# A change to a kernel

A Trainium2 kernel in raw Bass. Each change is traced through the code before it is run; then its result is given, and at the end why.

## The inputs

From the reference program:

~~~python
kernel_name = 'mk_gnn_preln_d4_gnn_r16_4f8170'
~~~

The reference program's inputs, by name, type and shape:

~~~text
x: float32 [625, 512]
src: int32 [20000]
dst: int32 [20000]
edge_attr_4: float32 [20000, 4]
edge_attr_64: float32 [20000, 64]
edge_attr_8: float32 [20000, 8]
edge_type_8: int32 [20000]
edge_weight: float32 [20000]
L0_gnn_W: float32 [512, 1024]
L0_gnn_b: float32 [512]
L1_gnn_basis0: float32 [4, 512, 512]
L1_gnn_comp0: float32 [8, 4]
L1_gnn_bias0: float32 [512]
L1_gnn_loop0: float32 [512, 512]
L1_gnn_basis1: float32 [4, 512, 512]
L1_gnn_comp1: float32 [8, 4]
L1_gnn_bias1: float32 [512]
L1_gnn_loop1: float32 [512, 512]
L2_gnn_W_up0: float32 [128, 128]
L2_gnn_W_up1: float32 [128, 128]
L2_gnn_W_mlp1: float32 [8, 64]
L2_gnn_W_mlp2: float32 [64, 64]
L2_gnn_W_mlp3: float32 [64, 64]
L2_gnn_W_mlp4: float32 [64, 512]
L2_gnn_W_out0: float32 [256, 128]
L2_gnn_W_out1: float32 [256, 128]
L3_gnn_W1: float32 [1088, 512]
L3_gnn_b1: float32 [512]
L3_gnn_W2: float32 [512, 512]
L3_gnn_b2: float32 [512]
L3_gnn_W3: float32 [1024, 512]
L3_gnn_b3: float32 [512]
L3_gnn_W4: float32 [512, 512]
L3_gnn_b4: float32 [512]
L3_gnn_gamma: float32 [512]
L3_gnn_beta: float32 [512]
~~~

## The kernel

This version passes the check below. Parts that the changes do not touch are left out, as marked.

~~~python
import numpy as np
import concourse.bass as bass
from concourse import mybir
from contextlib import ExitStack
FP32 = mybir.dt.float32
BF16 = mybir.dt.bfloat16
FP16 = mybir.dt.float16
I32 = mybir.dt.int32
U32 = mybir.dt.uint32
ALU = mybir.AluOpType
ACT = mybir.ActivationFunctionType
AX = mybir.AxisListType
P = 128
NODES, D, EDGES = 625, 512, 20000
NB, BN = 5, 125
# ... lines 16 to 18 left out
SG = TG * P
TH = TG // 2
HG = TH * P
RING = 4
NH = (EDGES + NB * (HG - 1)) // HG
NG = -(-NH // 2)
NH = 2 * NG
NT = NG * TG
RECORD = 80
A64, A8, SMALL, SRC, DST = 0, 64, 72, 77, 78
Y, WEIGHT = 0, 4
RELS, BASES = 8, 4
MUL, HID = 128, 64
CELL = 16
BUCKETS = NB * (P // CELL)
# ... lines 34 to 40 left out
BESIDE = (58, 72)
BATCH = 8
PW = NB * P
COEFS = 2 * BASES
# ... lines 45 to 51 stand in the diff
class Program:
    def __init__(self, nc, args, out):
        self.nc, self.inp, self.out = nc, args, out
        self.keep = ExitStack()
    def sb(self, name, shape, dt=FP32, ctx=None):
        return (ctx or self.keep).enter_context(self.nc.sbuf_tensor(name, shape, dt))
def constants(pg):
    nc = pg.nc
    pg.iota_free = pg.sb("iota_free", [P, P])
    pg.iota_src = pg.sb("iota_src", [P, PW], FP16)
    pg.iota_lane = pg.sb("iota_lane", [P, PT], BF16)
    pg.iota16 = pg.sb("iota16", [P, P], BF16)
    pg.lane_no = pg.sb("lane_no", [P, 1])
    pg.ident = pg.sb("ident", [P, P])
    pg.ones = pg.sb("ones", [P, P])
# ... lines 67 to 73 stand in the diff
    pg.src_row = pg.sb("src_row", [P, NT], U32)
    pg.dst_in_block = pg.sb("dst_in_block", [P, NT])
    pg.block_of_tile = pg.sb("block_of_tile", [P, NT])
    pg.block_of_half = pg.sb("block_of_half", [1, NH], I32)
    pg.slot_row = pg.sb("slot_row", [EP, EC], U32)
    pg.x = pg.sb("x", [BN, NB, D])
    pg.x_stats = pg.sb("x_stats", [BN, NB, 6])
    pg.h_room = pg.sb("h", [P, NB, D])
    pg.h = pg.h_room[0:BN, :, :]
    pg.hT = pg.sb("hT", [P, D // P, NODES])
    pg.iota_twice = pg.hT[:, :, :].rearrange("p f n -> p (f n)")[:, PT:2 * PT].bitcast(BF16)\
        .rearrange("p (t j) -> p t j", j=2)
    pg.sorted = nc.dram_tensor("sorted_records", [NT * P, RECORD], FP32).ap()
    pg.pair_keep, pg.pair_once = ExitStack(), ExitStack()
    pg.pairs = pg.sb("pairs", [P, NB, COEFS + 1, PW], ctx=pg.pair_keep)
    pg.edge_record = pg.sb("edge_record", [P, LANDED, RECORD], ctx=pg.pair_keep)
    pg.last_ends = pg.sb("last_ends", [EP, EARLY - FIRST, 2], ctx=pg.pair_keep)
    pg.pair_src = pg.sb("pair_src", [P, PT], ctx=pg.pair_once)
    pg.pair_cell = pg.sb("pair_cell", [P, PT, CELL], BF16, pg.pair_once)
    pg.pair_high = pg.sb("pair_high", [P, PT, COEFS + 1], BF16, pg.pair_once)
    pg.pair_rest = pg.sb("pair_rest", [P, PT, COEFS], FP16, pg.pair_once)
    pg.pair_lane = pg.sb("pair_lane", [EP, EC], BF16, pg.pair_once)
    pg.pair_tile = pg.sb("pair_tile", [EP, EC], BF16, pg.pair_once)
    pg.key_part = pg.sb("key_part", [EP, 2, EC], FP16, pg.pair_once)
    pg.weight_part = pg.sb("weight_part", [EP, 3, EC], ctx=pg.pair_once)
    pg.weight_16 = pg.sb("edge_weight_16", [EP, 2, EC], BF16, pg.pair_once)
    pg.late_ends = pg.sb("late_ends", [EP, FIRST, 2], ctx=pg.pair_once)
    pg.column_of_item = pg.sb("column_of_item", [1, NI], I32, pg.pair_once)
    room = pg.pairs[:, :, :, :].rearrange("p s n d -> p (s n d)")
    late, rank, empty = (EC - EARLY) * RECORD, EC * BUCKETS, NT * RECORD // 5
    pg.late_record = room[0:EP, 0:late].rearrange("p (j r) -> p j r", r=RECORD)
    pg.bucket_rank = room[0:EP, late:late + rank].rearrange("p (b j) -> p b j", j=EC)
    pg.blank = room[:, late + rank:late + rank + empty]
    halves = room[0:EP, late + rank + empty:late + rank + empty + rank].bitcast(BF16)
    pg.first_in_row = halves[:, 0:rank].rearrange("p (b j) -> p b j", j=EC)
    pg.bucket_mine = halves[:, rank:2 * rank].rearrange("p (b j) -> p b j", j=EC)
    used = late + rank + empty + rank
    pg.bucket_slot = room[0:EP, used:used + rank].rearrange("p (b j) -> p b j", b=BUCKETS)
    pg.emptied = pg.keep.enter_context(nc.semaphore("emptied"))
    pg.x_in = pg.keep.enter_context(nc.semaphore("x_in"))
    pg.record_in = pg.keep.enter_context(nc.semaphore("late_record_in"))
    pg.scattered = pg.keep.enter_context(nc.semaphore("record_scattered"))
    pg.late_scattered = pg.keep.enter_context(nc.semaphore("late_record_scattered"))
    pg.arrived = [pg.keep.enter_context(nc.semaphore(f"arrived{b}")) for b in range(RING * TG)]
    pg.landed = [0] * (RING * TG)
    with nc.semaphore("filled") as filled, nc.Block() as block:
        @block.gpsimd
        def _(pool):
# ... lines 122 to 125 left out
            nc.gpsimd.iota(pg.iota_src[:, :], [[BN, NB], [1, P]], base=0, channel_multiplier=0,
                           allow_small_or_imprecise_dtypes=True)
            nc.gpsimd.iota(pg.iota16[:, :], [[1, P]], base=0, channel_multiplier=0,
# ... lines 129 to 135 stand in the diff
            nc.gpsimd.memset(pg.ident[:, :], 0.0).then_inc(filled, 1)
            nc.gpsimd.memset(pg.ones[:, :], 1.0).then_inc(filled, 1)
            pool.wait_ge(filled, 2)
# ... lines 139 to 142 left out
            nc.gpsimd.affine_select(out=pg.before[:, :], in_=pg.ones[:, :], compare_op=ALU.is_gt, fill=0.0,
                                    base=0, pattern=[[1, P]], channel_multiplier=-1)
def place_edges(pg):
    nc = pg.nc
    with ExitStack() as ctx:
# ... lines 148 to 158 left out
        total = pg.sb("total", [P, BUCKETS], ctx=ctx)
# ... lines 160 to 207 left out
        def _(pool):
# ... lines 209 to 226 left out
            for n in range(2):
                pool.wait_ge(sem["weight_part"], n + 1)
                rest = weight if n == 0 else pg.weight_part[:, 2, :]
# ... lines 230 to 271 left out
            def link(ins):
                done[0] += 1
                ins.then_inc(sem["chain"], 1)
                dve.wait_ge(sem["chain"], done[0])
# ... lines 276 to 374 left out
def order_pairs(pg):
    nc = pg.nc
    names_ps = pg.pair_once.enter_context(nc.psum_tensor("pair_names_ps", [P, 512], FP32))
    pg.names = names_ps[:, :].bitcast(BF16)[:, 0:PW]
    x_mv = pg.sb("x_mv", [BN, NB, 2], ctx=pg.pair_once)
    x_sd = pg.sb("x_sd", [BN, NB], ctx=pg.pair_once)
    pg.x_rs = pg.sb("x_rs", [BN, NB], ctx=pg.pair_once)
    pg.x_nmr = pg.sb("x_nmr", [BN, NB], ctx=pg.pair_once)
    with ExitStack() as ctx:
# ... lines 384 to 406 left out
        pg.minus_src = room_T[:, PT * COEFS:PT * (COEFS + 1)]
# ... lines 408 to 413 left out
        RELS_IN_ORDER = (6, 7, 0, 1, 2, 3, 4, 5)
# ... lines 415 to 417 left out
        lanes_hot, keys_hot, weights_hot, rests_hot, free, zeroed, placed, comp_in, chain = (
            ctx.enter_context(nc.semaphore(n)) for n in (
                "pair_lanes_hot", "pair_keys_hot", "pair_weights_hot", "pair_rests_hot", "pair_hot_free", "pair_zeroed", "pair_placed",
                "pair_comp_in", "pair_chain"))
# ... lines 422 to 428 left out
        x_chain, x_var, x_root = (ctx.enter_context(nc.semaphore(f"x_{n}")) for n in ("chain", "var", "root"))
# ... lines 430 to 521 left out
            def link(ins):
                done[0] += 1
                ins.then_inc(chain, 1)
                dve.wait_ge(chain, done[0])
# ... lines 526 to 634 left out
        last = pg.nc.scalar.copy(pg.edge_record[0:EP, begin:begin + ends.shape[1], column], ends[:, :, n])
# ... lines 636 to 643 left out
        rest = pg.sb("cell_rest", [P, 2, 2, COEFS, CELL], FP16, ctx)
        ps = [ctx.enter_context(nc.psum_tensor(f"pairs_ps{h}", [P, 6, 256], FP32)) for h in range(2)]
        names = pg.names
        first_hot, off_made, second_hot, cells_made, used, added = (
            ctx.enter_context(nc.semaphore(f"pairs_{n}"))
            for n in ("first_hot", "off_made", "second_hot", "cells_made", "used", "added"))
# ... lines 650 to 740 left out
def gather_sems(pg, ctx, tag, ring=2):
# ... lines 742 to 744 left out
    sems["before"] = list(pg.landed)
# ... lines 746 to 748 left out
def normalize(pg, tag, columns=None, sp_work=None, pool_work=None, pe_work=None, halves=False, room=None, stats=None):
# ... lines 750 to 754 left out
        mv = pg.sb(f"{tag}_mv", [BN, NB, 2], ctx=ctx)
        sd = pg.sb(f"{tag}_sd", [BN, NB], ctx=ctx)
        rs = pg.sb(f"{tag}_rs", [BN, NB], ctx=ctx)
        nmr = pg.sb(f"{tag}_nmr", [BN, NB], ctx=ctx)
        ps = [ctx.enter_context(nc.psum_tensor(f"{tag}_ps{i}", [P, D // P, P], FP32)) for i in range(2)]
        chain, var, root, scaled, normed, turned, high_made, taken = (
            ctx.enter_context(nc.semaphore(f"{tag}_{n}"))
            for n in ("chain", "var", "root", "scaled", "normed", "turned", "high_made", "taken"))
# ... lines 763 to 834 left out
def accumulate(nc, out, pairs):
    for n, (lhsT, rhs) in enumerate(pairs):
        last = nc.tensor.matmul(out, lhsT, rhs, start=(n == 0), stop=(n == len(pairs) - 1))
    return last
def nodes_of(b):
    return slice(b * BN, (b + 1) * BN)
# ... lines 841 to 843 left out
UT = 2 * TG
class ConvLoad:
    def __init__(self, pg, ctx):
        self.full = pg.sb("conv_w", [P, 4, D], ctx=ctx)
        self.w_in, self.w_split = (ctx.enter_context(pg.nc.semaphore(f"conv_{n}")) for n in ("w_in", "w_split"))
# ... lines 849 to 855 left out
        self.bias = pg.sb("conv_bias", [BN, CONVS, D], ctx=ctx)
# ... lines 857 to 887 left out
        bias = pg.sb("bias0", [BN, D], ctx=ctx)
        total = pg.sb("total0", [BN, D], ctx=ctx)
        totalT = pg.sb("total0T", [P, 2, 4, BN], BF16, ctx)
        count = pg.sb("count0", [BN, NB], ctx=ctx)
        share = pg.sb("share0", [BN, NB], ctx=ctx)
        count_ps = ctx.enter_context(nc.psum_tensor("count_ps", [P, D], FP32))
        bias_in, counted, made, scaled, turned, high, low, out_made, added, biased, split, chain = (
            ctx.enter_context(nc.semaphore(f"first_{n}")) for n in (
                "bias_in", "counted", "made", "scaled", "turned", "high", "low", "out_made", "added", "biased",
                "split", "chain"))
# ... lines 898 to 906 left out
        turn_ps = [ctx.enter_context(nc.psum_tensor(f"mean_turn{n}", [P, 4, P], FP32)) for n in range(2)]
        out_ps = [ctx.enter_context(nc.psum_tensor(f"first_out{n}", [P, D], FP32)) for n in range(2)]
# ... lines 909 to 1010 left out
            def link(ins):
                done[0] += 1
                ins.then_inc(chain, 1)
                dve.wait_ge(chain, done[0])
# ... lines 1015 to 1058 left out
def relation_conv(pg, c, room, stats):
# ... lines 1060 to 1062 left out
    CU = LANDED // (2 * UT)
# ... lines 1064 to 1161 left out
            def turn(u):
                pe.wait_ge(low_made, u + 1)
                if u >= 1:
                    pe.wait_ge(turned_taken, u)
                for t in range(UT):
                    last = nc.tensor.transpose(halves_ps[:, t * P:(t + 1) * P],
                                               parts[:, t, :, :].rearrange("p n a -> p (n a)"), pg.ident16[:, :])
                last.then_inc(turned_made, 1)
# ... lines 1170 to 1217 left out
            def take(u):
                act.wait_ge(turned_made, u + 1)
                if u >= 1:
                    act.wait_ge(stored, 16 * u)
                nc.scalar.copy(turned[:, :], halves_ps[:, :]).then_inc(turned_taken, 1)
# ... lines 1223 to 1253 left out
            def link(ins):
                done[0] += 1
                ins.then_inc(chain, 1)
                dve.wait_ge(chain, done[0])
# ... lines 1258 to 1334 left out
def message_pass(pg, tag, tableU, total, room, later):
# ... lines 1336 to 1339 left out
    with ExitStack() as ctx:
# ... lines 1341 to 1358 left out
        factor_ps = ctx.enter_context(nc.psum_tensor("u_factor_ps", [P, 512], FP32))
# ... lines 1360 to 1369 left out
        def upper(x):
            return x.bitcast(BF16)[..., 1::2]
# ... lines 1372 to 1450 left out
            def scatter(g, h, k):
                t = g * TG + k
                if k % TH == 0 and g >= 1:
                    pe.wait_ge(summed, 2 * (g - 1) + k // TH + 1)
                if k == 0:
                    pe.wait_ge(hot_ready, g + 1)
                pe.wait_ge(msg_dve, t + 1 + TG)
                pe.wait_ge(msg_act, t + 1)
                nc.tensor.matmul(sum_ps[k // TH][0:BN, 0:D], hot[:, g % HOTS * TG + k, :], msg[:, k, 0:D],
                                 start=(k % TH == 0), stop=(k % TH == TH - 1))
                nc.tensor.matmul(sum_ps[k // TH][0:BN, D:M], hot[:, g % HOTS * TG + k, :], msg[:, k, D:M],
                                 start=(k % TH == 0), stop=(k % TH == TH - 1)).then_inc(scattered, 1)
# ... lines 1463 to 1479 left out
        def _(act):
# ... lines 1481 to 1485 left out
            def vector_paths(g, h, k):
                t = g * TG + k
                act.wait_ge(t12_ready, t + 1)
                for m, at in enumerate((0, 2, 3, 4)):
                    of = slice(MUL, 2 * MUL) if m else slice(0, MUL)
                    last = nc.scalar.activation(msg[:, k, at * MUL:(at + 1) * MUL], t12[:, k % 2, of], ACT.Copy,
                                                scale=pg.record[:, bass.ds(t, 1), Y + m])
# ... lines 1493 to 1513 left out
        def _(dve):
# ... lines 1515 to 1527 left out
            def turn(g, r, k):
                for b in (r * TG + k, r * TG + k + 1):
                    dve.wait_ge(sems["arrived"][b], sems["before"][b] + g // RING * 16 + 16)
                nc.vector.tensor_tensor(
                    turned[:, k:k + 2, :, :],
                    got[:, r * TG + k:r * TG + k + 2, MUL:D].rearrange("p k (m u) -> p k m u", m=3),
                    factors[:, g * TG + k:g * TG + k + 2, :].rearrange("p k (m a) -> p k m a", a=1)
                    .broadcast_to([P, 2, 3, MUL]), ALU.mult).then_inc(turned_made, 1)
# ... lines 1536 to 1573 left out
            dve.sem_inc(sems["gather_free"], RING * TG)
            dve.sem_inc(msg_dve, TG)
            dve.sem_inc(scattered, 2 * TG)
# ... lines 1577 to 1579 left out
            nc.vector.tensor_tensor(w4_parts[:, :, 1, :], w4[:, :, :], w4_parts[:, :, 0, :],
                                    ALU.subtract).then_inc(parts_made, 1)
            dve.wait_ge(held, 1)
            hot_group(0)
            hid3_low_part(0, 0)
            for k in (0, 2):
# ... lines 1586 to 1592 stand in the diff
    bias2 = later.bias2
    got, sems, attr_in = gathers.got, gathers.sems, gathers.attr_in
    attrT, dst_all = gathers.attrT, gathers.dst_all
    with ExitStack() as ctx:
        hot = pg.sb("e_hot", [P, 2 * TG, P], BF16, ctx)
        hotT = pg.sb("e_hotT", [BN, 2, SG], BF16, ctx)
        off_lane = pg.sb("e_off_lane", [BN, 2, SG], BF16, ctx)
        offs_made = ctx.enter_context(nc.semaphore("e_offs_made"))
        first = pg.sb("e_first", [P, 2, 4, SG], ctx=ctx)
        first_low = pg.sb("e_first_low", [P, 2, 4, SG], BF16, ctx)
        msg_low = pg.sb("e_msg_low", [P, 2, 2, D], BF16, ctx)
# ... lines 1604 to 1619 stand in the diff
        def steps(eng, body):
            def group(g, r, at):
                for u in range(2):
                    body(2 * g + u, g, r, u, at)
            group_by_group(eng, group)
        def ahead_of(at):
            return at + 2 < NG
        @block.sync
        def _(sp):
            def attributes(g, h):
                sp.wait_ge(pre_ready, 2 * g - 2 + 2 * RING)
                gathers.attributes(pg, sp, g, h)
# ... lines 1632 to 1634 left out
            for i in range(len(loads)):
# ... lines 1636 to 1638 left out
                for to, src in loads[i]:
                    sp.dma_start(to, src).then_inc(later.tail_in, 16)
            with sp.Fori(len(loads), NG // 2) as i:
# ... lines 1642 to 1644 left out
        def _(pool):
            def low_of_first(n, r, u):
                pool.wait_ge(mish1_ready, n + 1 + 2)
                full = first[:, r % 2, 2 * u:2 * u + 2, :]
# ... lines 1649 to 1654 stand in the diff
            def body(n, g, r, u, at):
                if at + 2 < NG or (at + 2 == NG and u == 0):
                    low_of_first(n + AHEAD - 1, r + 1 + u, 1 - u)
                if at + RING < NG:
                    if u == 0:
                        pool.wait_ge(pre_ready, 2 * (g + RING) + 2)
                        gathers.rows(pg, pool, g + RING, r)
                    gathers.gather(pg, table_src, r, 2 * u)
                    gathers.gather(pg, table_src, r, 2 * u + 1)
                low_of_second(n, u)
            for g in range(2, RING):
                gathers.rows(pg, pool, g, g)
# ... lines 1667 to 1672 left out
        def _(pe):
            def first_layer(n, g, r, u):
                h = r % 2
                blocks = [nc.tensor.value_load(pg.block_of_half[0:1, bass.ds(2 * g + half, 1)], min_val=0,
# ... lines 1677 to 1684 left out
                for i in range(2):
                    f = 2 * u + i
                    cols = slice(f * P, (f + 1) * P)
                    ps = pre_ps[u][:, i, :]
# ... lines 1689 to 1696 left out
                    for k in range(TG):
                        for part in range(2):
                            last = nc.tensor.matmul(pre_ps[u][:, i, k * P:(k + 1) * P],
# ... lines 1700 to 1702 left out
            def second_layer(n, g, r, u, i):
# ... lines 1704 to 1706 left out
                tile = slice(k * P, (k + 1) * P)
                pairs = []
                for f in range(4):
                    high, low = upper(first[:, r % 2, f, tile]), first_low[:, r % 2, f, tile]
# ... lines 1711 to 1717 stand in the diff
                    for part, half in enumerate((upper(act2[:, u, i, :]), msg_low[:, u, i, :])):
# ... lines 1719 to 1737 stand in the diff
                act.wait_ge(pre_ready, n + 1 + 2 * RING)
                act.wait_ge(mish1_ready, n - 1 + 2)
                nc.scalar.activation(act1[:, u, :, :], pre_ps[u][:, :, :], ACT.Exp).then_inc(grown1, 1)
            def grow2(n, u):
                act.wait_ge(two_biased, 2 * n + 2 + 2)
                act.wait_ge(scattered, n - 1 + 2)
                nc.scalar.activation(act2[:, u, :, :], lin2[:, u, :, :], ACT.Exp).then_inc(grown2, 1)
            def log1(n, u):
                act.wait_ge(widened1, n + 1)
                nc.scalar.activation(act1[:, u, :, :], act1[:, u, :, :], ACT.Ln, scale=LOG_SCALE,
                                     bias=pg.log_bias[:, 0:1]).then_inc(logged1, 1)
            def log2(n, u):
                act.wait_ge(widened2, n + 1)
                nc.scalar.activation(act2[:, u, :, :], act2[:, u, :, :], ACT.Ln, scale=LOG_SCALE,
                                     bias=pg.log_bias[:, 0:1]).then_inc(logged2, 1)
            def share1(n, u):
                act.wait_ge(logged1, n + 1)
                nc.scalar.activation(act1[:, u, :, :], act1[:, u, :, :], ACT.Exp, scale=-1.0,
                                     bias=pg.share_bias[:, 0:1]).then_inc(den1_ready, 1)
            def share2(n, u):
                act.wait_ge(logged2, n + 1)
                nc.scalar.activation(act2[:, u, :, :], act2[:, u, :, :], ACT.Exp, scale=-1.0,
                                     bias=pg.share_bias[:, 0:1]).then_inc(den2_ready, 1)
# ... lines 1761 to 1773 left out
            def hot_columns(g, h):
                act.wait_ge(attr_in[h], (g - h) * 16 + 32)
                act.wait_ge(pre_ready, 2 * g - 2 + 2 * RING)
                nc.scalar.activation(off_lane[:, h, :], dst_all[:, h, :], ACT.Abs,
                                     bias=gathers.minus_lane[:, 0:1]).then_inc(offs_made, 1)
                act.wait_ge(offs_made, g + 1)
                nc.scalar.activation(hotT[:, h, :], off_lane[:, h, :], ACT.Relu, bias=pg.ones[0:BN, 0:1],
                                     scale=-1.0).then_inc(hotT_ready, 1)
# ... lines 1782 to 1792 left out
        def _(dve):
# ... lines 1794 to 1800 left out
            def widen1(n, u):
                dve.wait_ge(grown1, n + 1)
                nc.vector.scalar_tensor_tensor(out=act1[:, u, :, :], in0=act1[:, u, :, :], scalar=2.0,
                                               in1=act1[:, u, :, :], op0=ALU.add, op1=ALU.mult).then_inc(widened1, 1)
            def widen2(n, u):
                dve.wait_ge(grown2, n + 1)
                nc.vector.scalar_tensor_tensor(out=act2[:, u, :, :], in0=act2[:, u, :, :], scalar=2.0,
                                               in1=act2[:, u, :, :], op0=ALU.add, op1=ALU.mult).then_inc(widened2, 1)
            def final1(n, g, r, u):
                dve.wait_ge(den1_ready, n + 1)
                dve.wait_ge(two_ready, 4 * g - 4 + 4 * 2)
                nc.vector.scalar_tensor_tensor(out=first[:, r % 2, 2 * u:2 * u + 2, :], in0=act1[:, u, :, :], scalar=1.0,
                                               in1=pre_ps[u][:, :, :], op0=ALU.subtract, op1=ALU.mult,
                                               reverse0=True).then_inc(mish1_ready, 1)
            def bias(n, u, i):
                dve.wait_ge(mish2_ready, n - 1 + 2)
                dve.wait_ge(two_ready, 2 * n + i + 1 + 4 * 2)
                nc.vector.tensor_tensor(lin2[:, u, i, :], two_ps[:, i, :], bias2[:, :], ALU.add)\
                    .then_inc(two_biased, 1)
            def final2(n, u):
                dve.wait_ge(den2_ready, n + 1)
# ... lines 1822 to 1827 stand in the diff
                dve.wait_ge(added, n + 2)
                into = total[:, bass.ds(at, 1), :].rearrange("p a d -> p (a d)")
                nc.vector.tensor_tensor(into, into, sum_ps[u][0:BN, :], ALU.add).then_inc(added, 1)
            def body(n, g, r, u, at):
                more = ahead_of(at)
                last = at == NG - 1 and u == 1
# ... lines 1834 to 1836 left out
                if at + 2 < NG or (at + 2 == NG and u == 0):
# ... lines 1838 to 1916 left out
EDGE_LOADS, TAIL_LOADS = 9, 7
def up_rows(pg, room, table):
    nc = pg.nc
    with ExitStack() as ctx:
# ... lines 1921 to 1923 left out
        w_in, made, taken = (ctx.enter_context(nc.semaphore(f"up_{n}")) for n in ("w_in", "made", "taken"))
# ... lines 1925 to 1970 left out
            def turn(b):
                if b >= 2:
                    pe.wait_ge(first_taken, b - 1)
                    pe.wait_ge(second_taken, b - 1)
                for f in range(8):
                    last = nc.tensor.transpose(turn_ps[b % 2][f // 4][:, f % 4, 0:BN],
                                               total[:, b, f * P:(f + 1) * P], pg.ident[0:BN, 0:BN])
                last.then_inc(turned, 1)
# ... lines 1979 to 2003 left out
            def link(ins):
                done[0] += 1
                ins.then_inc(chain, 1)
                dve.wait_ge(chain, done[0])
            def take(b):
                dve.wait_ge(turned, b + 1)
                if b >= 2:
                    dve.wait_ge(made, b - 1)
                nc.vector.tensor_copy(totalT[:, b % 2, 4:8, :], turn_ps[b % 2][1][:, :, 0:BN]).then_inc(second_taken, 1)
# ... lines 2013 to 2064 left out
def edge_tables(pg, later, table, by_dst, w_attr, w_attr_rest, w2, gathers, total):
    nc = pg.nc
    pg.dst_row = nc.dram_tensor("dst_row", [NG, SG], BF16).ap()
    with ExitStack() as ctx:
# ... lines 2069 to 2073 left out
        turn_ps = ctx.enter_context(nc.psum_tensor("dst_turn_ps", [P, 2, P], FP32))
        dst_made, dst_taken, src_made, src_high, src_taken, to_made, to_taken, to_high, w_high, stored, table_stored, cleared = (
# ... lines 2076 to 2146 left out
        def _(sp):
            sp.wait_ge(dst_taken, 1)
            to = pg.dst_row.rearrange("g (k p) -> (g k) p", p=P)
            for n, (t0, size) in enumerate(spans):
                sp.dma_start(to[t0:t0 + size, :], dst_turned[0:size, n, :]).then_inc(stored, 16)
            for g in range(2):
                gathers.attributes(pg, sp, g, g)
            for b in range(NB):
                sp.wait_ge(src_taken, b + 1)
                sp.dma_start(table[nodes_of(b), :], rows[:, b, :, :].rearrange("p a d -> p (a d)"))\
                    .then_inc(table_stored, 16)
                if b == 1:
                    sp.wait_ge(stored, 16 * 2)
# ... lines 2160 to 2169 stand in the diff
        stats = pg.sb("f_stats", [BN, NB, 6], ctx=ctx)
        mv = pg.sb("f_mv", [BN, NB, 2], ctx=ctx)
# ... lines 2172 to 2232 stand in the diff
                nc.gpsimd.tensor_tensor(pg.h[:, b, :], pg.h[:, b, :], b4, ALU.add).then_inc(h_ready, 1)
            for b in range(NB):
                nc.gpsimd.tensor_tensor(pg.x[:, b, :], pg.x[:, b, :], beta, ALU.add).then_inc(x_ready, 1)
        @block.scalar
# ... lines 2237 to 2268 stand in the diff
            def link(ins):
# ... lines 2270 to 2324 stand in the diff
                sp.wait_ge(final, b + 1)
                sp.dma_start(pg.out[nodes_of(b), :], pg.x[:, b, :]).then_inc(stored, 16)
            sp.wait_ge(stored, 16 * NB)
def layer3(pg, later):
    nc = pg.nc
    normalize(pg, "n3", stats=pg.x_stats)
    table = nc.dram_tensor("src_table", [NODES, 2 * D], BF16).ap()
    with ExitStack() as ctx:
        total = pg.sb("total3", [BN, NB, D], ctx=ctx)
        with ExitStack() as edges:
            by_dst = pg.sb("by_dst", [BN, NB, 2, D], BF16, edges)
            w_attr = pg.sb("w_attr", [P, D], BF16, edges)
            w_attr_rest = pg.sb("w_attr_rest", [P, D], BF16, edges)
# ... lines 2338 to 2345 stand in the diff
        layer2(pg, later)
        layer3(pg, later)
STAGES = [constants, place_edges, order_pairs, build_pairs, layers_0_and_1, layers_2_and_3]
OUT_SHAPE = (NODES, D)
# ... lines 2350 to 2355 left out
def kernel(**inputs):
# ... lines 2357 to 2371 left out
    result = run_bass_kernel_spmd(nc, [arrays], core_ids=[0])
    return result.results[0]["out_0_dram"]
~~~

## The check

Each version is built for the chip and then run in the instruction-level simulator with its race detector on. The run must end, and the outputs must be finite and agree with the reference within bounds. A version can fail by a data race, a semaphore race, a deadlock, NaN or inf, wrong values, a read of memory that it has not written, or a refusal by the build. The simulator fills memory that was never written with NaN and refuses most reads of bytes that still belong to an earlier tile.

## Change 1, to the kernel above

~~~diff
--- before.py
+++ after.py
@@ -45,7 +45,6 @@
 NAMED = 0x3F80
 SILU_2MOM = 1.679177
 EPS = 1e-5
-LIMIT = 20.0
 LOG_SCALE = 0.75 * 2.0 ** -64
 LOG_BIAS = 2.0 * LOG_SCALE
 SHARE_BIAS = float(np.log(2.0) + np.log(LOG_SCALE))
@@ -67,7 +66,6 @@
     pg.ident16 = pg.sb("ident16", [P, P], BF16)
     pg.before = pg.sb("before", [P, P])
     pg.ones16 = pg.sb("ones16", [P, 1], BF16)
-    pg.ln2 = pg.sb("ln2", [P, 1])
     pg.log_bias = pg.sb("log_bias", [P, 1])
     pg.share_bias = pg.sb("share_bias", [P, 1])
     pg.record = pg.sb("slot_record", [P, NT, 4])
@@ -129,7 +127,6 @@
                            allow_small_or_imprecise_dtypes=True)
             nc.gpsimd.iota(pg.lane_no[:, :], [[1, 1]], base=0, channel_multiplier=1,
                            allow_small_or_imprecise_dtypes=True)
-            nc.gpsimd.memset(pg.ln2[:, :], float(np.log(2.0)))
             nc.gpsimd.memset(pg.log_bias[:, :], LOG_BIAS)
             nc.gpsimd.memset(pg.share_bias[:, :], SHARE_BIAS)
             nc.gpsimd.memset(pg.ones16[:, :], 1.0)
@@ -1586,7 +1583,7 @@
                 turn(0, 0, k)
             inner(0, 0)
             group_by_group(dve, body)
-def edge_mlp_pass(pg, table_src, by_dst, w_attr, w_attr_rest, w2, later, gathers, total):
+def edge_mlp_pass(pg, table_src, by_dst, w_attr, w_attr_rest, w2, later, gathers, total, pre_ps):
     nc = pg.nc
     UNITS = 2 * NG
     AHEAD = 4
@@ -1604,16 +1601,15 @@
         act1 = pg.sb("e_act1", [P, 2, 2, SG], ctx=ctx)
         act2 = pg.sb("e_act2", [P, 2, 2, D], ctx=ctx)
         lin2 = pg.sb("e_lin2", [P, 2, 2, D], ctx=ctx)
-        pre_ps = [ctx.enter_context(nc.psum_tensor(f"e_pre_ps{n}", [P, 2, SG], FP32)) for n in range(2)]
         two_ps = ctx.enter_context(nc.psum_tensor("e_two_ps", [P, 2, D], FP32))
         sum_ps = [ctx.enter_context(nc.psum_tensor(f"e_sum_ps{n}", [P, D], FP32)) for n in range(2)]
         (hot_ready, scattered, hotT_ready, pre_ready, grown1, widened1, logged1, den1_ready,
          mish1_ready, low1, two_ready, two_biased, grown2, widened2, logged2, den2_ready, mish2_ready,
-         low2, added) = (
+         low2, last_low2, added) = (
             ctx.enter_context(nc.semaphore(f"e_{n}")) for n in (
                 "hot_ready", "scattered", "hotT_ready", "pre_ready", "grown1", "widened1",
                 "logged1", "den1_ready", "mish1_ready", "low1", "two_ready", "two_biased", "grown2",
-                "widened2", "logged2", "den2_ready", "mish2_ready", "low2", "added"))
+                "widened2", "logged2", "den2_ready", "mish2_ready", "low2", "last_low2", "added"))
         block = ctx.enter_context(nc.Block())
         def upper(x):
             return x.bitcast(BF16)[..., 1::2]
@@ -1649,6 +1645,8 @@
                 nc.gpsimd.tensor_tensor(first_low[:, r % 2, 2 * u:2 * u + 2, :], full, upper(full),
                                         ALU.subtract).then_inc(low1, 1)
             def low_of_second(n, u):
+                if n >= UNITS - 2:
+                    return
                 pool.wait_ge(mish2_ready, n + 1 + 2)
                 nc.gpsimd.tensor_tensor(msg_low[:, u, :, :], act2[:, u, :, :], upper(act2[:, u, :, :]),
                                         ALU.subtract).then_inc(low2, 1)
@@ -1711,7 +1709,10 @@
                     pairs += [(high, w2[:, 0, f, :]), (high, w2[:, 1, f, :]), (low, w2[:, 0, f, :])]
                 accumulate(nc, two_ps[:, i, :], pairs).then_inc(two_ready, 1)
             def scatter(n, g, r, u):
-                pe.wait_ge(low2, n + 1 + 2)
+                if n < UNITS - 2:
+                    pe.wait_ge(low2, n + 1 + 2)
+                else:
+                    pe.wait_ge(last_low2, n + 3 - UNITS)
                 pe.wait_ge(hot_ready, g + 1)
                 pe.wait_ge(added, n + 1)
                 for i in range(2):
@@ -1719,19 +1720,31 @@
                         last = nc.tensor.matmul(sum_ps[u][:, :], hot[:, (r % 2) * TG + 2 * u + i, :],
                                                 half, start=(i == 0 and part == 0), stop=(i == 1 and part == 1))
                 last.then_inc(scattered, 1)
+            def own_part(b):
+                ps = pre_ps[b // 2][0:BN, b % 2, :]
+                for f in range(4):
+                    nc.tensor.matmul(ps, pg.hT[:, f, nodes_of(b)], later.big[:, 0, f, :], start=(f == 0), stop=False)
             def body(n, g, r, u, at):
                 second_layer(n, g, r, u, 0)
-                if at >= 1:
+                if 1 <= at < NG - 2:
                     scatter(n - 2, g - 1, (r - 1) % RING, u)
                 second_layer(n, g, r, u, 1)
+                if at >= NG - 2:
+                    scatter(n - 2, g - 1, (r - 1) % RING, u)
                 if ahead_of(at):
                     first_layer(n + AHEAD, g + 2, (r + 2) % RING, u)
             pe.sem_inc(pre_ready, 2 * RING)
             for n in range(AHEAD):
                 first_layer(n, n // 2, n // 2, n % 2)
             steps(pe, body)
-            for u in range(2):
-                scatter(UNITS - 2 + u, NG - 1, (NG - 1) % RING, u)
+            pe.wait_ge(mish1_ready, UNITS + 2)
+            pe.wait_ge(later.tail_in, 16 * TAIL_LOADS)
+            own_part(0)
+            own_part(1)
+            scatter(UNITS - 2, NG - 1, (NG - 1) % RING, 0)
+            own_part(2)
+            scatter(UNITS - 1, NG - 1, (NG - 1) % RING, 1)
+            own_part(3)
         @block.scalar
         def _(act):
             def grow1(n, u):
@@ -1822,6 +1835,11 @@
                 nc.vector.scalar_tensor_tensor(out=act2[:, u, :, :], in0=act2[:, u, :, :], scalar=1.0,
                                                in1=lin2[:, u, :, :], op0=ALU.subtract, op1=ALU.mult,
                                                reverse0=True).then_inc(mish2_ready, 1)
+                if n >= UNITS - 2:
+                    dve.wait_ge(mish2_ready, n + 1 + 2)
+                    dve.wait_ge(scattered, n - 1 + 2)
+                    nc.vector.tensor_tensor(msg_low[:, u, :, :], act2[:, u, :, :], upper(act2[:, u, :, :]),
+                                            ALU.subtract).then_inc(last_low2, 1)
             def add(n, u):
                 at = nc.vector.value_load(pg.block_of_half[0:1, bass.ds(n, 1)], min_val=0, max_val=NB - 1)
                 dve.wait_ge(scattered, n + 1 + 2)
@@ -2160,10 +2178,10 @@
                     for g in range(2):
                         gathers.destinations(pg, sp, g, g)
             sp.wait_ge(table_stored, 16 * NB)
-def node_tail(pg, later, total):
+def node_tail(pg, later, total, pre_ps):
     nc = pg.nc
     with ExitStack() as ctx:
-        totalT = pg.sb("total3T", [P, 2, 4, BN], ctx=ctx)
+        totalT = pg.sb("total3T", [P, 3, 4, BN], ctx=ctx)
         uT = pg.sb("u_nodesT", [P, 2, 4, BN], ctx=ctx)
         u = pg.sb("u_nodes", [BN, NB, D], ctx=ctx)
         e = pg.sb("e_nodes", [BN, NB, D], ctx=ctx)
@@ -2172,61 +2190,62 @@
         sd = pg.sb("f_sd", [BN, NB], ctx=ctx)
         rs = pg.sb("f_rs", [BN, NB], ctx=ctx)
         nmr = pg.sb("f_nmr", [BN, NB], ctx=ctx)
-        turn_ps = [ctx.enter_context(nc.psum_tensor(f"tail_turn{n}", [P, 4, P], FP32)) for n in range(2)]
-        u_ps = [ctx.enter_context(nc.psum_tensor(f"tail_u{n}", [P, D], FP32)) for n in range(2)]
-        u_turn_ps = [ctx.enter_context(nc.psum_tensor(f"tail_ut{n}", [P, 4, P], FP32)) for n in range(2)]
-        out_ps = [ctx.enter_context(nc.psum_tensor(f"tail_out{n}", [P, D], FP32)) for n in range(2)]
-        (turned, taken, made, clamped, grown, mish_chain, shared, mished, u_turned, u_taken, out_made, summed,
-         h_ready, x_ready, var, root, scaled, normed, chain, final, stored) = (
+        turn_ps = [ctx.enter_context(nc.psum_tensor(f"tail_turn{n}", [P, 4, P], FP32)) for n in range(3)]
+        last_ps = ctx.enter_context(nc.psum_tensor("tail_last", [P, D], FP32))
+        node_ps = [pre_ps[b // 2][0:BN, b % 2, :] for b in range(NB - 1)] + [last_ps[0:BN, :]]
+        (turned, taken, made, biased, grown, widened, logged, shared, mished, u_turned, u_taken,
+         out_made, h_ready, x_ready, var, root, scaled, normed, chain, final, stored) = (
             ctx.enter_context(nc.semaphore(f"tail_{n}")) for n in (
-                "turned", "taken", "made", "clamped", "grown", "mish_chain", "shared", "mished", "u_turned", "u_taken",
-                "out_made", "summed", "h_ready", "x_ready", "var", "root", "scaled", "normed", "chain", "final",
-                "stored"))
+                "turned", "taken", "made", "biased", "grown", "widened", "logged", "shared", "mished", "u_turned",
+                "u_taken", "out_made", "h_ready", "x_ready", "var", "root", "scaled", "normed", "chain",
+                "final", "stored"))
         b3, b4, gamma, beta = (later.rows[:, n, :] for n in range(4))
-        batches = [range(0, NB - 1), range(NB - 1, NB)]
         block = ctx.enter_context(nc.Block())
         @block.tensor
         def _(pe):
             def turn(b):
-                if b >= 2:
-                    pe.wait_ge(taken, b - 1)
+                if b >= 3:
+                    pe.wait_ge(taken, b - 2)
                 for f in range(4):
-                    last = nc.tensor.transpose(turn_ps[b % 2][:, f, 0:BN], total[:, b, f * P:(f + 1) * P],
+                    last = nc.tensor.transpose(turn_ps[b % 3][:, f, 0:BN], total[:, b, f * P:(f + 1) * P],
                                                pg.ident[0:BN, 0:BN])
                 last.then_inc(turned, 1)
             def first(b):
-                if b >= 2:
-                    pe.wait_ge(clamped, b - 1)
-                for f in range(4):
-                    nc.tensor.matmul(u_ps[b % 2][0:BN, :], pg.hT[:, f, nodes_of(b)], later.big[:, 0, f, :],
-                                     start=(f == 0), stop=False)
-                if b + 1 < NB:
-                    turn(b + 1)
                 pe.wait_ge(taken, b + 1)
                 for f in range(4):
-                    last = nc.tensor.matmul(u_ps[b % 2][0:BN, :], totalT[:, b % 2, f, :], later.big[:, 1, f, :],
+                    last = nc.tensor.matmul(node_ps[b], totalT[:, b % 3, f, :], later.big[:, 1, f, :],
                                             start=False, stop=(f == 3))
                 last.then_inc(made, 1)
-            def second(b):
+            def turn_u(b):
                 pe.wait_ge(mished, b + 1)
-                if b >= 2:
-                    pe.wait_ge(u_taken, b - 1)
+                if b < 3:
+                    pe.wait_ge(taken, b + 3)
+                else:
+                    pe.wait_ge(u_taken, b - 2)
                 for f in range(4):
-                    last = nc.tensor.transpose(u_turn_ps[b % 2][:, f, 0:BN], u[:, b, f * P:(f + 1) * P],
+                    last = nc.tensor.transpose(turn_ps[(NB + b) % 3][:, f, 0:BN], u[:, b, f * P:(f + 1) * P],
                                                pg.ident[0:BN, 0:BN])
                 last.then_inc(u_turned, 1)
-                if b >= 2:
-                    pe.wait_ge(summed, b - 1)
+            def second(b):
                 pe.wait_ge(u_taken, b + 1)
-                accumulate(nc, out_ps[b % 2][0:BN, :], [(uT[:, b % 2, f, :], later.big[:, 2, f, :])
-                                                        for f in range(4)]).then_inc(out_made, 1)
-            turn(0)
-            pe.wait_ge(later.tail_in, 16 * TAIL_LOADS)
-            first(0)
-            for b in range(1, NB):
+                pe.wait_ge(biased, b + 1)
+                accumulate(nc, node_ps[b], [(uT[:, b % 2, f, :], later.big[:, 2, f, :])
+                                            for f in range(4)]).then_inc(out_made, 1)
+            for b in range(3):
+                turn(b)
+            for f in range(4):
+                nc.tensor.matmul(node_ps[NB - 1], pg.hT[:, f, nodes_of(NB - 1)], later.big[:, 0, f, :],
+                                 start=(f == 0), stop=False)
+            for b in range(NB):
                 first(b)
-                second(b - 1)
-            second(NB - 1)
+                if b + 3 < NB:
+                    turn(b + 3)
+                elif b >= 3:
+                    turn_u(b - 3)
+            for b in range(NB):
+                second(b)
+                if b + 2 < NB:
+                    turn_u(b + 2)
         @block.gpsimd
         def _(pool):
             for b in range(NB):
@@ -2237,32 +2256,45 @@
         def _(act):
             def take(b):
                 act.wait_ge(turned, b + 1)
+                if b >= 3:
+                    act.wait_ge(made, b - 2)
+                nc.scalar.copy(totalT[:, b % 3, :, :], turn_ps[b % 3][:, :, 0:BN]).then_inc(taken, 1)
+            def take_u(b):
+                act.wait_ge(u_turned, b + 1)
                 if b >= 2:
-                    act.wait_ge(made, b - 1)
-                nc.scalar.copy(totalT[:, b % 2, :, :], turn_ps[b % 2][:, :, 0:BN]).then_inc(taken, 1)
-            def mish(b):
-                act.wait_ge(clamped, b + 1)
-                nc.scalar.activation(e[:, b, :], e[:, b, :], ACT.Exp).then_inc(mish_chain, 1)
-                act.wait_ge(mish_chain, 3 * b + 1)
-                nc.scalar.activation(e[:, b, :], e[:, b, :], ACT.Square, bias=pg.ones[0:BN, 0:1]).then_inc(mish_chain, 1)
-                act.wait_ge(mish_chain, 3 * b + 2)
-                nc.scalar.activation(e[:, b, :], e[:, b, :], ACT.Ln, bias=pg.ones[0:BN, 0:1]).then_inc(mish_chain, 1)
-                act.wait_ge(mish_chain, 3 * b + 3)
+                    act.wait_ge(out_made, b - 1)
+                nc.scalar.copy(uT[:, b % 2, :, :], turn_ps[(NB + b) % 3][:, :, 0:BN]).then_inc(u_taken, 1)
+            def grow(b):
+                act.wait_ge(biased, b + 1)
+                nc.scalar.activation(e[:, b, :], u[:, b, :], ACT.Exp).then_inc(grown, 1)
+            def share(b):
+                act.wait_ge(widened, b + 1)
+                nc.scalar.activation(e[:, b, :], e[:, b, :], ACT.Ln, scale=LOG_SCALE,
+                                     bias=pg.log_bias[0:BN, 0:1]).then_inc(logged, 1)
+                act.wait_ge(logged, b + 1)
                 nc.scalar.activation(e[:, b, :], e[:, b, :], ACT.Exp, scale=-1.0,
-                                     bias=pg.ln2[0:BN, 0:1]).then_inc(shared, 1)
-            take(0)
-            take(1)
-            for b in range(NB):
-                mish(b)
+                                     bias=pg.share_bias[0:BN, 0:1]).then_inc(shared, 1)
+            def spread(b):
+                act.wait_ge(var, b + 1)
+                nc.scalar.sqrt(sd[:, b:b + 1], sd[:, b:b + 1]).then_inc(root, 1)
+            def norm(b):
+                act.wait_ge(scaled, b + 1)
+                nc.scalar.activation(e[:, b, :], e[:, b, :], ACT.Identity, bias=nmr[:, b:b + 1],
+                                     scale=rs[:, b:b + 1]).then_inc(normed, 1)
+            for b in range(3):
+                take(b)
+            for b in range(NB):
+                grow(b)
+                if b >= 3:
+                    take_u(b - 3)
+                share(b)
+                if b + 3 < NB:
+                    take(b + 3)
+            for b in range(NB):
                 if b + 2 < NB:
-                    take(b + 2)
-            for n, blocks in enumerate(batches):
-                act.wait_ge(var, n + 1)
-                nc.scalar.sqrt(sd[:, blocks.start:blocks.stop], sd[:, blocks.start:blocks.stop]).then_inc(root, 1)
-                act.wait_ge(scaled, n + 1)
-                for b in blocks:
-                    nc.scalar.activation(e[:, b, :], e[:, b, :], ACT.Identity, bias=nmr[:, b:b + 1],
-                                         scale=rs[:, b:b + 1]).then_inc(normed, 1)
+                    take_u(b + 2)
+                spread(b)
+                norm(b)
         @block.vector
         def _(dve):
             done = [0]
@@ -2270,55 +2302,46 @@
                 done[0] += 1
                 ins.then_inc(chain, 1)
                 dve.wait_ge(chain, done[0])
-            def clamp(b):
+            def bias(b):
                 dve.wait_ge(made, b + 1)
-                link(nc.vector.tensor_tensor(u[:, b, :], u_ps[b % 2][0:BN, :], b3, ALU.add))
-                nc.vector.tensor_scalar(e[:, b, :], u[:, b, :], LIMIT, None, ALU.min).then_inc(clamped, 1)
-            def second(b):
+                nc.vector.tensor_tensor(u[:, b, :], node_ps[b], b3, ALU.add).then_inc(biased, 1)
+            def widen(b):
+                dve.wait_ge(grown, b + 1)
+                nc.vector.scalar_tensor_tensor(out=e[:, b, :], in0=e[:, b, :], scalar=2.0, in1=e[:, b, :],
+                                               op0=ALU.add, op1=ALU.mult).then_inc(widened, 1)
+            def mish(b):
                 dve.wait_ge(shared, b + 1)
+                dve.wait_ge(biased, b + 1)
                 nc.vector.scalar_tensor_tensor(out=u[:, b, :], in0=e[:, b, :], scalar=1.0, in1=u[:, b, :],
                                                op0=ALU.subtract, op1=ALU.mult, reverse0=True).then_inc(mished, 1)
-                dve.wait_ge(u_turned, b + 1)
-                if b >= 2:
-                    dve.wait_ge(out_made, b - 1)
-                nc.vector.tensor_copy(uT[:, b % 2, :, :], u_turn_ps[b % 2][:, :, 0:BN]).then_inc(u_taken, 1)
             def rest(b):
                 dve.wait_ge(out_made, b + 1)
                 dve.wait_ge(h_ready, b + 1)
                 dve.wait_ge(mished, b + 1)
-                link(nc.vector.tensor_tensor(e[:, b, :], out_ps[b % 2][0:BN, :], pg.h[:, b, :], ALU.add))
-                dve.sem_inc(summed, 1)
+                link(nc.vector.tensor_tensor(e[:, b, :], node_ps[b], pg.h[:, b, :], ALU.add))
                 link(nc.vector.bn_stats(out=stats[:, b, :], in_=e[:, b, :]))
                 link(nc.vector.bn_aggr(out=mv[:, b, :], in_=stats[:, b, :]))
-            def variance(blocks):
-                at = slice(blocks.start, blocks.stop)
-                nc.vector.tensor_scalar(sd[:, at], mv[:, at, 1], EPS, None, ALU.add).then_inc(var, 1)
-            def factors(n, blocks):
-                at = slice(blocks.start, blocks.stop)
-                dve.wait_ge(root, n + 1)
-                link(nc.vector.reciprocal(rs[:, at], sd[:, at]))
-                nc.vector.scalar_tensor_tensor(out=nmr[:, at], in0=mv[:, at, 0], scalar=-1.0, in1=rs[:, at],
-                                               op0=ALU.mult, op1=ALU.mult).then_inc(scaled, 1)
+                nc.vector.tensor_scalar(sd[:, b:b + 1], mv[:, b, 1:2], EPS, None, ALU.add).then_inc(var, 1)
+                dve.wait_ge(root, b + 1)
+                link(nc.vector.reciprocal(rs[:, b:b + 1], sd[:, b:b + 1]))
+                nc.vector.scalar_tensor_tensor(out=nmr[:, b:b + 1], in0=mv[:, b, 0:1], scalar=-1.0,
+                                               in1=rs[:, b:b + 1], op0=ALU.mult, op1=ALU.mult).then_inc(scaled, 1)
             def result(b):
                 dve.wait_ge(normed, b + 1)
                 dve.wait_ge(x_ready, b + 1)
                 link(nc.vector.tensor_tensor(e[:, b, :], e[:, b, :], gamma, ALU.mult))
                 nc.vector.tensor_tensor(pg.x[:, b, :], pg.x[:, b, :], e[:, b, :], ALU.add).then_inc(final, 1)
-            clamp(0)
-            for b in range(1, NB):
-                clamp(b)
-                second(b - 1)
-                if b >= 2:
-                    rest(b - 2)
-            second(NB - 1)
-            rest(NB - 2)
-            variance(batches[0])
-            factors(0, batches[0])
-            rest(NB - 1)
-            variance(batches[1])
-            factors(1, batches[1])
-            for b in range(NB):
-                result(b)
+            bias(0)
+            for b in range(NB):
+                widen(b)
+                if b + 1 < NB:
+                    bias(b + 1)
+                mish(b)
+            for b in range(NB):
+                rest(b)
+                if b >= 1:
+                    result(b - 1)
+            result(NB - 1)
         @block.sync
         def _(sp):
             for b in range(NB):
@@ -2338,8 +2361,9 @@
             w2 = pg.sb("w2", [P, 2, 4, D], BF16, edges)
             gathers = EdgeGathers(pg, edges)
             edge_tables(pg, later, table, by_dst, w_attr, w_attr_rest, w2, gathers, total)
-            edge_mlp_pass(pg, table, by_dst, w_attr, w_attr_rest, w2, later, gathers, total)
-        node_tail(pg, later, total)
+            pre_ps = [ctx.enter_context(nc.psum_tensor(f"e_pre_ps{n}", [P, 2, SG], FP32)) for n in range(2)]
+            edge_mlp_pass(pg, table, by_dst, w_attr, w_attr_rest, w2, later, gathers, total, pre_ps)
+        node_tail(pg, later, total, pre_ps)
 def layers_2_and_3(pg):
     with ExitStack() as ctx:
         later = LaterWeights(pg, ctx)
~~~

### Trace

1. The hunks, in order.
- The constant `LIMIT`, the buffer `pg.ln2` and its memset go.
- `edge_mlp_pass` takes `pre_ps` as an argument. Semaphore `last_low2` is added.
- Pool `low_of_second` returns for n >= UNITS-2. PE `scatter` waits on `last_low2` for those units.
- PE gets `own_part(b)` into the `pre_ps` banks. The scatter moves behind the second `second_layer` for at >= NG-2, and the tail order changes.
- DVE `final2` computes `msg_low` for the last two units.
- `node_tail` gets `pre_ps`, a 3-slot `totalT`, 3 `turn_ps` banks, `last_ps`, `node_ps`, a new mish, and new PE, ACT and DVE orders.
- `layer3` allocates `pre_ps` in `ctx`.

2. Sizes. 2000-element slots and `accumulate` over D=512 fit TG=4, SG=512. NH starts as (20000+5*255)//256 = 83, so NG=42 and UNITS=84. PSUM in the edge pass: `pre_ps` 2x2 banks, `two_ps` 2, `sum_ps` 2, giving 8. In `node_tail`: 4 + 3 (`turn_ps`, [P,4,P] FP32 = 2 KiB each) + 1 (`last_ps`) = 8. This is exactly full. `edge_tables` returns before `pre_ps` is entered, and its own PSUM sits in its own `with`. `totalT` grows by 2000 B after the edge buffers are released, so no sum is needed.

3. Is n a plain integer in `if n >= UNITS - 2`? The definition of `group_by_group` is left out. `at + 2 < NG` is compared in Python, and `scatter` in `message_pass` compares `g >= 1` and indexes `hot[:, g % HOTS * TG + k, :]`. These uses are consistent with integers, but the deciding line is not printed. Some doubt stays.

4. Low parts of units 82 and 83. Pool skips both. DVE does `wait_ge(mish2_ready, n+3)` on its own product, then `wait_ge(scattered, n+1)`, then writes `msg_low[:, u]`. With two initial increments, scattered >= 83 for n=82 means scatter(80) is complete, so the old readers of slot 0 have ended. Pool's earlier write of that slot was read by scatter(80) after `low2`, so it is ordered too. `scatter(82)` waits for `last_low2` >= 1 and scatter(83) for >= 2, both incremented only by DVE in order. Does the DVE wait add a cycle? `grow2(n)` already waits for the same `scattered` value before `den2_ready(n)` can rise. It adds none.

5. The moved scatter, at=40 and 41. For n=82, second_layer(82,0), second_layer(82,1), then scatter(80). Can second_layer(82,1) depend on scatter(80)? Its waits are left out. If it waits for bias(81,1) to free `two_ps[:, 1]`, that bias needs `mish2_ready` 82, so final2(79), whose grow2(79) needs `scattered` 80, so scatter(77). That was issued in body 79. The printed chain does not close. The place of `add` between DVE biases is in lines left out, so an order cycle there cannot be excluded, only called unlikely.

6. `own_part` overwriting `pre_ps`. PE waits `mish1_ready` >= UNITS+2 = 86, which means final1(83) is complete; final1 is the last reader, after grow1. Both are done for every unit. The same value was needed, through low1 and `first`, by second_layer(83). `tail_in` >= 112 is a full total of all 7 loads, issued by SP before its `Fori`, as the Trainium skill page on DMA requires (only the full count means landed). `pg.hT` is written by no printed line of the edge pass.

7. Does the accumulation survive? The PSUM page says a first matmul clears bits of its whole bank in the quadrants written. own_part(0..3) writes four separate banks, `pre_ps[b // 2][.., b % 2, :]` being 2 KiB each. The scatters write `sum_ps`, elsewhere. `turn_ps` and `last_ps` take the four other banks. So `first(b)` with start=False adds onto the own part. `node_ps[4]` is started inside `node_tail` before first(4). Closed.

8. `turn_ps` reuse. turn(3) waits taken >= 1, turn(4) >= 2. turn_u(0) uses bank 5%3=2, last held by turn(2): taken >= 3. turn_u(1): bank 0, turn(3), taken >= 4. turn_u(2): bank 1, turn(4), taken >= 5. turn_u(3): bank 2, turn_u(0), u_taken >= 1. turn_u(4): u_taken >= 2. All match. `totalT` slot 0 for take(3) waits made >= 1. `uT` slot for take_u(2) waits out_made >= 1.

9. Deadlock trace in `node_tail`. ACT: take 0,1,2; grow0, share0, take3; grow1, share1, take4; grow2, share2; grow3, take_u0, share3; grow4, take_u1, share4. PE: turn 0-2, first0, turn3, first1, turn4, first2, first3, turn_u0, first4, turn_u1. DVE: bias0, widen0, bias1, mish0, widen1, bias2, mish1, and on. bias1 needs made 2, available without take3. first3 needs taken 4, after share0, after widen0: fine. turn_u0 needs mish0, before bias4 in DVE order, so first4 is reached once take4 follows share1. grow4 needs bias4, then made 5: reached. take_u1 needs turn_u1, after mish1: reached.

10. Second half. second0, turn_u2, second1, turn_u3, second2 (u_taken 3). ACT take_u2 needs out_made 1 and u_turned 3, then spread0 needs rest(0), which needs out_made 1. Middle trip: take_u4 needs turn_u4, after second2, after take_u2; out_made 3 also. rest(2) needs out_made 3, and its root 3 comes from spread2 behind take_u4. Last: second4 needs u_taken 5, rest(4), root 5, result(4). No cycle.

11. Data hazards. grow reads `u[b]` after `biased`; mish overwrites it after `shared`, so grow has finished. widen and share act in place under `grown`, `widened`, `logged`. second(b) restarts `node_ps[b]` after biased >= b+1, the only reader of the first result. rest overwrites `e[b]` after `mished`. Same-engine reads in rest go through `link`, which the VectorE page demands; `sd` goes through `var` and `root`. nmr is published by `scaled`, and rs was completed by the link before it. Closed.

12. `later.rows` now has its `tail_in` wait in the edge block on PE; Pool's first `b4` read has no wait in `node_tail` in either version, and DVE's `b3` follows `made`. PE's wait precedes the block's end, so the change only strengthens the order.

13. Values. With w = e(e+2), Ln gives ln(s(w+2)), and Exp with scale -1 and bias ln2+ln s gives 2/(w+2). One minus that, times u, is mish. Without the clamp at 20, w overflows only for u above about 44. The range of u is not printed. Even inf would give a share of 0 and a right u, but inf on the way could be flagged. For a node pre-activation that size is unlikely.

14. Names and operands. The 21 tail semaphores and their names align, as does `last_low2` in both edge lists. Remaining uses of `pg.ln2` or `LIMIT` could only be in left-out lines. The GpSimd work touches SBUF only, and the new PSUM operands are on ACT, DVE and PE.

15. Weighing. No fault is found. The riskiest new access is `own_part` writing `pre_ps` in the running edge block, closed by `pe.wait_ge(mish1_ready, UNITS + 2)`. Remaining doubts are the hidden order of DVE's adds, the integer nature of n, and the unclamped exponential. The forecast is a pass.

Verdict before the run: it passes the check (chance of passing: 83 in 100).

### Result

The version passed the check. It also gave the right result on a Trainium2 chip.

## Why change 1 passed

A near version failed with a semaphore race:

~~~text
SemaphoreRace: DVE (I-30006) increments semaphore 167:e_low2 from 84 to 85 and is not ordered after PE (I-25787)'s wait for it >= 84, which can be met by Pool (I-14462) (incremented it to 84) and also by this update: on hardware the wait may pass after either.
~~~

From that version to this one (the hunks that bear on the fault; 3 others are left out):

~~~diff
--- before.py
+++ after.py
@@ -1608,9 +1606,9 @@
         (hot_ready, scattered, hotT_ready, pre_ready, grown1, widened1, logged1, den1_ready,
          mish1_ready, low1, two_ready, two_biased, grown2, widened2, logged2, den2_ready, mish2_ready,
-         low2, added) = (
+         low2, last_low2, added) = (
             ctx.enter_context(nc.semaphore(f"e_{n}")) for n in (
                 "hot_ready", "scattered", "hotT_ready", "pre_ready", "grown1", "widened1",
                 "logged1", "den1_ready", "mish1_ready", "low1", "two_ready", "two_biased", "grown2",
-                "widened2", "logged2", "den2_ready", "mish2_ready", "low2", "added"))
+                "widened2", "logged2", "den2_ready", "mish2_ready", "low2", "last_low2", "added"))
         block = ctx.enter_context(nc.Block())
         def upper(x):
@@ -1712,5 +1710,8 @@
                 accumulate(nc, two_ps[:, i, :], pairs).then_inc(two_ready, 1)
             def scatter(n, g, r, u):
-                pe.wait_ge(low2, n + 1 + 2)
+                if n < UNITS - 2:
+                    pe.wait_ge(low2, n + 1 + 2)
+                else:
+                    pe.wait_ge(last_low2, n + 3 - UNITS)
                 pe.wait_ge(hot_ready, g + 1)
                 pe.wait_ge(added, n + 1)
@@ -1839,5 +1840,5 @@
                     dve.wait_ge(scattered, n - 1 + 2)
                     nc.vector.tensor_tensor(msg_low[:, u, :, :], act2[:, u, :, :], upper(act2[:, u, :, :]),
-                                            ALU.subtract).then_inc(low2, 1)
+                                            ALU.subtract).then_inc(last_low2, 1)
             def add(n, u):
                 at = nc.vector.value_load(pg.block_of_half[0:1, bass.ds(n, 1)], min_val=0, max_val=NB - 1)
~~~

The place most likely to break is the moved `msg_low` work for the last two units, because its producer changes from Pool to DVE while earlier Pool updates are still awaited. UNITS is 84, so Pool makes units up to 81 and DVE makes 82 and 83.

The near version kept one semaphore. Scatter 81 waits for `low2` >= 84, the value Pool's update for unit 81 should give. Before that increment, DVE's `final2` for unit 82 waits for `den2_ready` >= 83, for its own `mish2_ready` and for `scattered` >= 83, which is scatter 80. Nothing puts its increment after PE's wait for 84 or after Pool's increment to 84. The message says the same: DVE raises `e_low2` from 84 to 85 and is not ordered after PE's wait for >= 84. If DVE's increment came before Pool's, PE could read `msg_low` slot 1 before Pool had written it. That order was not run.

Here DVE ends with `.then_inc(last_low2, 1)` and PE takes `pe.wait_ge(last_low2, n + 3 - UNITS)`, that is 1 and 2. `low2` keeps Pool's increments for units up to 81. The rule comes from the message: a wait must not be satisfiable by a different update that is ordered neither after it nor after the updates it counts.

The other reuse, `own_part` into `pre_ps`, holds through `pe.wait_ge(mish1_ready, UNITS + 2)`, which is 86.

The trace in hindsight. The forecast was right. Step 4 decided it: the last two scatters wait on `last_low2`, "incremented only by DVE in order". It did not say why a shared `low2` would fail, and step 15 ranked `own_part` as riskier.

Step 2 is false in "2000-element slots": a `totalT` slot is 4*125 = 500 FP32 elements, 2000 bytes. Its 83, 42 and 84 recount correctly, with TG=4 inferred from left-out lines, and the message's 84 fits n=81.

Steps 3 and 5 rested on left-out lines. The pass settles that the Python tests on `n` work and that the moved scatter causes no deadlock. Step 13 guessed the range of u; the result settles it for the test's inputs only. The two starting increments in step 4 also come from unprinted lines.

To carry over. When the last trips of a loop move a producer to another engine, check whether its increment can meet a wait still meant for the old producer's last update; a separate semaphore per producer, with waits recounted from its start, removes that ambiguity.
